# A change to a kernel

A Trainium2 kernel in raw Bass for eight cores. Each change is traced through the code before it is run; then its result is given, and at the end why.

## The inputs

From the reference program:

~~~python
kernel_name = 'mk_flamingo_gated_d1_seqx_r8_f29c62'
~~~

The reference program's inputs, by name, type and shape, before any split over the cores:

~~~text
x: float32 [16, 128, 128]
ctx_1024: float32 [16, 77, 128]
g_xattn: float32 [1]
g_ffn: float32 [1]
L0_xattn_Wq: float32 [128, 128]
L0_xattn_Wkv: float32 [128, 256]
L0_xattn_Wproj: float32 [128, 128]
L0_xattn_q_gamma: float32 [8]
L0_xattn_k_gamma: float32 [8]
L0_ffn_Wg: float32 [128, 8]
L0_ffn_bg: float32 [8]
L0_ffn_W1: float32 [8, 128, 512]
L0_ffn_b1: float32 [8, 512]
L0_ffn_W3: float32 [8, 128, 512]
L0_ffn_b3: float32 [8, 512]
L0_ffn_W2: float32 [8, 512, 128]
L0_ffn_b2: float32 [8, 128]
~~~

## The kernel

This version passes the check below.

~~~python
import numpy as np
import concourse.bass as bass
from concourse import mybir
from concourse.alu_op_type import AluOpType as ALU
from contextlib import ExitStack
CORES = 8
BATCHES = 16
NB = BATCHES // CORES
P = 128
D = 128
T = NB * P
HEADS = 16
HD = D // HEADS
KEYS = 77
KP = KEYS + 1
FF = 512
EXPERTS = 8
FB = FF // P
UNITS = EXPERTS * FB
EW = 3 * FF
SLOT = 32
ROWG = P // SLOT
BLK = HEADS // ROWG
VPITCH = SLOT + HD
NK = NB * KEYS
LN_EPS, RMS_EPS, TOP_EPS = 1e-5, 1e-6, 1e-6
PAIRS = UNITS // 2
EP = FB // 2
LAG = 3
FFB = 4
NCH = 2
A_COLS = dict(wq=D, wkv=2 * D, ctxT=NB * KP, xT=T)
B_COLS = dict(ident=P, gq=HD, gk=HD, bg=EXPERTS, iota=EXPERTS, sel_e=EXPERTS, wg=EXPERTS, b1=UNITS, b3=UNITS,
              b2=D, wp=D)
def places(cols):
    at, start = {}, 0
    for name, width in cols.items():
        at[name] = slice(start, start + width)
        start += width
    return at, start
A_AT, A_W = places(A_COLS)
B_AT, B_W = places(B_COLS)
KV_AT, XT_AT, WP_AT = A_AT["wkv"].start, A_AT["xT"].start, B_AT["wp"].start
ON_VECTOR = (1, 2)
EARLY = 3
WARM = dict(start=10, norm=4, large=4, ln=4, var=3, x2=6)
FIRST_STEPS, STEPS = 5, 3
ADDED = (6, 7, 9, 11, 13)
def piece(k):
    return slice(k * FF, (k + 1) * FF)
def build(nc, in_a, in_b, in_g, in_w, out):
    f32, f32r, u32 = mybir.dt.float32, mybir.dt.float32r, mybir.dt.uint32
    ACT, AX = mybir.ActivationFunctionType, mybir.AxisListType
    with ExitStack() as stack:
        def sb(name, shape, dt=f32):
            return stack.enter_context(nc.sbuf_tensor(name, shape, dt))
        def sem(name):
            return stack.enter_context(nc.semaphore(name))
        a_sb, b_sb = sb("a_sb", [P, A_W]), sb("b_sb", [P, WP_AT])
        xT, wq, wkv = (a_sb[:, A_AT[n]] for n in ("xT", "wq", "wkv"))
        ctxT = a_sb[:, A_AT["ctxT"]].rearrange("p (b t) -> p b t", b=NB)[:, :, 0:KEYS]
        ident, iota, gq, gk = (b_sb[:, B_AT[n]] for n in ("ident", "iota", "gq", "gk"))
        bg, wg = (b_sb[:, B_AT[n]] for n in ("bg", "wg"))
        wp_sb = sb("wp_sb", [P, D])
        wp = wp_sb[:, :]
        b1, b3 = (b_sb[:, B_AT[n]] for n in ("b1", "b3"))
        b2_twice = b_sb[0:2 * EXPERTS, B_AT["b2"]]
        sel_e_raw = b_sb[0:2 * EXPERTS, B_AT["sel_e"]]
        gates = sb("gates", [P, 2])
        w_raw = sb("w_raw", [P, EXPERTS, EW])
        w_hi, w_lo = sb("w_hi", [P, EXPERTS, 2 * FF], f32r), sb("w_lo", [P, EXPERTS, 2 * FF], f32r)
        sel_e = sb("sel_e", [2 * EXPERTS, EXPERTS], f32r)
        mean_w, eps_w = sb("mean_w", [P, P]), sb("eps_w", [P, P])
        center, head_w = sb("center", [P, P]), sb("head_w", [P, P])
        filler = sb("filler", [P, 2 * P], f32r)
        of_head, of_row, of_dim = sb("of_head", [P, HEADS]), sb("of_row", [P, BLK]), sb("of_dim", [P, HD])
        pick = sb("pick", [P, BLK], f32r)
        gam, gcol = sb("gam", [P, HD]), sb("gcol", [P, 1])
        wc, pad = sb("wc", [P, D]), sb("pad", [P, 1])
        bias_q, bias_k, bias_x = sb("bias_q", [P, 1]), sb("bias_k", [P, 1]), sb("bias_x", [P, 1])
        ksq, kln, ky, kt, ku, kg, kn = (sb(n, [P, NK]) for n in ("ksq", "kln", "ky", "kt", "ku", "kg", "kn"))
        xsq, qsq, qln, qy, qt, qu, qg, qS = (
            sb(n, [P, NB, P]) for n in ("xsq", "qsq", "qln", "qy", "qt", "qu", "qg", "qS"))
        kbd = sb("kbd", [P, NB, BLK, KEYS])
        m_t, mS = sb("m_t", [P, NB, P]), sb("mS", [P, NB, P], f32r)
        va, ones = sb("va", [KEYS, NB, ROWG, BLK * VPITCH]), sb("ones", [KEYS, BLK * VPITCH])
        probs = sb("probs", [KEYS, NB, ROWG, BLK * P])
        rden, oT = sb("rden", [P, NB, P]), sb("oT", [P, NB, P])
        wpg, wpc, wsum, wmean = sb("wpg", [P, D]), sb("wpc", [P, D]), sb("wsum", [P, 1]), sb("wmean", [P, 1])
        csq, cln, cy, ct, cu, cg = (sb(n, [P, NB, P]) for n in ("csq", "cln", "cy", "ct", "cu", "cg"))
        x2 = sb("x2", [P, NB, P])
        x2h, x2l = sb("x2h", [P, T], f32r), sb("x2l", [P, T], f32r)
        lg, ex, pr = (sb(n, [P, NB, EXPERTS]) for n in ("lg", "ex", "pr"))
        r4, s4 = sb("r4", [P, NB]), sb("s4", [P, NB])
        top, topi, topf = sb("top", [P, NB, 8]), sb("topi", [P, NB, 8], u32), sb("topf", [P, NB, 2])
        e12, cw = sb("e12", [P, NB, 2, EXPERTS]), sb("cw", [P, NB, EXPERTS])
        c_st = sb("c_st", [P, NB, 2 * EXPERTS], f32r)
        cT = sb("cT", [2 * EXPERTS, T], f32r)
        cbc = sb("cbc", [P, EXPERTS // 2, 2 * T])
        hf = sb("hf", [P, FFB, 2 * T])
        yt, acc = sb("yt", [P, 2, T]), sb("acc", [P, T])
        bank = [stack.enter_context(nc.psum_tensor(f"bank{i}", [P, 512], f32)) for i in range(8)]
        cm_ps, xc_ps, q_ps, k_ps = bank[0][:, 0:D], bank[7][:, 0:T], [bank[1][:, 0:P], bank[2][:, 0:P]], bank[3][:, 0:NK]
        msq_ps, msk_ps, v_ps = [bank[4][:, 0:P], bank[5][:, 0:P]], bank[6][:, 0:NK], bank[0][0:KEYS, 0:T]
        max_ps = [[bank[3], bank[6], bank[4], bank[7]], [bank[5], bank[3], bank[6], bank[5]]]
        mT_ps = bank[0][:, 0:P]
        score = [[bank[1], bank[2], bank[4], bank[7]], [bank[5], bank[3], bank[6], bank[0]]]
        o_ps = [bank[1][:, 0:P], bank[4][:, 0:P]]
        den_ps = [bank[1][:, P:2 * P], bank[2][:, 0:P]]
        c_ps, var_ps = [bank[7][:, 0:P], bank[5][:, 0:P]], [bank[1][:, 0:P], bank[3][:, 0:P]]
        x1_ps = bank[6][:, 0:T]
        lg_ps = bank[2][:, 0:NB * EXPERTS]
        cT_ps, base_ps = bank[3][0:2 * EXPERTS, 0:T], bank[3][:, 0:T]
        cbc_ps = [bank[2], bank[3]]
        up = [(bank[0], bank[1])[(t - (t > 2)) % 2] for t in range(PAIRS)]
        gate = [(bank[4], bank[5])[(t - (t > 2)) % 2] for t in range(PAIRS)]
        up[2], gate[2], up[PAIRS - 1], gate[PAIRS - 1] = bank[3], bank[7], bank[2], bank[3]
        y_ps = [bank[6 + e % 2][:, 0:T] for e in range(EXPERTS - 1)] + [up[PAIRS - 3][:, 0:T]]
        wq_in, kv_in, xT_in, id_in, b_in, wp_in, g_in, out_done = (
            sem(n) for n in ("wq_in", "kv_in", "xT_in", "id_in", "b_in", "wp_in", "g_in", "out_done"))
        w_in = [sem(f"w_in{e}") for e in range(EXPERTS)]
        hi_done = [sem(f"hi_done{e}") for e in range(EXPERTS)]
        lo_done = [sem(f"lo_done{e}") for e in range(EXPERTS)]
        init, pool_init, center_done, head_done, row_done, pick_done, sel_done, tanh_done = (
            sem(n) for n in ("init", "pool_init", "center_done", "head_done", "row_done", "pick_done", "sel_done",
                             "tanh_done"))
        dve_step = sem("dve_step")
        cm_full, wc_done, k_full, xc_full, q_full, v_full = (
            sem(n) for n in ("cm_full", "wc_done", "k_full", "xc_full", "q_full", "v_full"))
        ksq_done, xsq_done, qsq_done, v_done = (sem(n) for n in ("ksq_done", "xsq_done", "qsq_done", "v_done"))
        msk_full, msq_full = sem("msk_full"), sem("msq_full")
        kln_done, ky_done, kt_done, kg_done, ku_done, kn_done, kbd_done = (
            sem(n) for n in ("kln_done", "ky_done", "kt_done", "kg_done", "ku_done", "kn_done", "kbd_done"))
        kbd1_done = sem("kbd1_done")
        qln_done, qy_done, qt_done, qg_done, qu_done, qS_done = (
            sem(n) for n in ("qln_done", "qy_done", "qt_done", "qg_done", "qu_done", "qS_done"))
        max_full, max_done, mT_full = sem("max_full"), sem("max_done"), sem("mT_full")
        mS_done = [sem(f"mS_done{b}") for b in range(NB)]
        score_full, probs_done = sem("score_full"), sem("probs_done")
        den_full, o_full, rden_done, oT_done = (sem(n) for n in ("den_full", "o_full", "rden_done", "oT_done"))
        wpg_done, wpc_done = sem("wpg_done"), sem("wpc_done")
        c_full, csq_done, var_full, x1_full, x1_done = (
            sem(n) for n in ("c_full", "csq_done", "var_full", "x1_full", "x1_done"))
        cln_done, cy_done, ct_done, cg_done, cu_done, x2_done = (
            sem(n) for n in ("cln_done", "cy_done", "ct_done", "cg_done", "cu_done", "x2_done"))
        x2h_done, x2l_done, lg_full, lg_done, ex_done, route_step = (
            sem(n) for n in ("x2h_done", "x2l_done", "lg_full", "lg_done", "ex_done", "route_step"))
        cT_full, cT_done, base_full = (sem(n) for n in ("cT_full", "cT_done", "base_full"))
        up_full, gate_full, silu_done, h_done, down_done = (
            sem(n) for n in ("up_full", "gate_full", "silu_done", "h_done", "down_done"))
        cbc_full, cbc_done, y_read, acc_done, out_ready = (
            sem(n) for n in ("cbc_full", "cbc_done", "y_read", "acc_done", "out_ready"))
        ROUTED = 14
        block = stack.enter_context(nc.Block())
        def nth(b, j):
            return b * ROWG + j
        def rows(r):
            return slice(SLOT * r, SLOT * (r + 1))
        def cols(i):
            return slice(P * i, P * (i + 1))
        def before(t):
            return t - 3 if t in (3, 4) else t - 2
        @block.sync
        def _(sp):
            sp.dma_start(a_sb[:, 0:KV_AT], in_a[:, 0:KV_AT]).then_inc(wq_in, 16)
            sp.dma_start(a_sb[:, KV_AT:XT_AT], in_a[:, KV_AT:XT_AT]).then_inc(kv_in, 16)
            sp.dma_start(a_sb[:, XT_AT:A_W], in_a[:, XT_AT:A_W]).then_inc(xT_in, 16)
            for e in range(EXPERTS):
                sp.dma_start(w_raw[:, e, :], in_w[e, :, :]).then_inc(w_in[e], 16)
            sp.wait_ge(out_ready, NB)
            sp.dma_start(out, acc[:, :]).then_inc(out_done, 16)
            sp.wait_ge(out_done, 16)
        @block.gpsimd
        def _(pool):
            def split_lo(e, k):
                pool.wait_ge(hi_done[e], k + 1)
                s = piece(k)
                nc.gpsimd.tensor_tensor(w_lo[:, e, s], w_raw[:, e, s], w_hi[:, e, s].bitcast(f32),
                                        ALU.subtract).then_inc(lo_done[e], 1)
            nc.gpsimd.memset(m_t[:, :, :], 0.0).then_inc(pool_init, 1)
            nc.gpsimd.memset(va[:, :, :, :], 0.0).then_inc(pool_init, 1)
            nc.gpsimd.memset(ones[:, :], 0.0).then_inc(pool_init, 1)
            pool.wait_ge(pool_init, 3)
            nc.gpsimd.memset(ones[:, :].rearrange("p (i s) -> p i s", i=BLK)[:, :, 0:HD], 1.0).then_inc(pool_init, 1)
            pool.wait_ge(kn_done, 1)
            pool.wait_ge(row_done, 1)
            nc.gpsimd.tensor_tensor(kbd[:, 1, :, :], kn[:, KEYS:NK].unsqueeze(1).to_broadcast([P, BLK, KEYS]),
                                    of_row[:, :].unsqueeze(2).to_broadcast([P, BLK, KEYS]), ALU.mult).then_inc(kbd1_done, 1)
            for e in range(EXPERTS):
                if e == EARLY:
                    pool.wait_ge(x2l_done, NB)
                for k in range(NCH):
                    split_lo(e, k)
        @block.scalar
        def _(act):
            act.dma_start(b_sb[:, 0:P], in_b[:, 0:P]).then_inc(id_in, 16)
            act.dma_start(b_sb[:, P:WP_AT], in_b[:, P:WP_AT]).then_inc(b_in, 16)
            act.dma_start(gates[:, :], in_g).then_inc(g_in, 16)
            nc.scalar.preload_act_table_set("natural_log_exp_and_others")
            for i in range(BLK):
                act.dma_start(wp_sb[rows(i), :], in_b[:, WP_AT:B_W].rearrange("(r i d) c -> i r d c", r=ROWG, i=BLK)[i]
                              ).then_inc(wp_in, 16)
            def split_hi(e, k):
                act.wait_ge(w_in[e], 16)
                s = piece(k)
                nc.scalar.copy(w_hi[:, e, s], w_raw[:, e, s]).then_inc(hi_done[e], 1)
            act.wait_ge(k_full, 1)
            nc.scalar.activation(ksq[:, :], k_ps, ACT.Square).then_inc(ksq_done, 1)
            act.wait_ge(xc_full, 1)
            nc.scalar.activation(xsq[:, :, :].rearrange("p b t -> p (b t)"), xc_ps, ACT.Square).then_inc(xsq_done, 1)
            for b in range(NB):
                act.wait_ge(q_full, b + 1)
                nc.scalar.activation(qsq[:, b, :], q_ps[b], ACT.Square).then_inc(qsq_done, 1)
            act.wait_ge(init, 3)
            act.wait_ge(msk_full, 1)
            nc.scalar.activation(kln[:, :], msk_ps, ACT.Ln, bias=bias_k[:, 0:1]).then_inc(kln_done, 1)
            act.wait_ge(kln_done, 1)
            nc.scalar.activation(ky[:, :], kln[:, :], ACT.Exp, scale=-0.5).then_inc(ky_done, 1)
            act.wait_ge(ky_done, 1)
            nc.scalar.activation(kt[:, :], ky[:, :], ACT.Square).then_inc(kt_done, 1)
            for b in range(NB):
                act.wait_ge(msq_full, b + 1)
                nc.scalar.activation(qln[:, b, :], msq_ps[b], ACT.Ln, bias=bias_q[:, 0:1]).then_inc(qln_done, 1)
                act.wait_ge(qln_done, b + 1)
                nc.scalar.activation(qy[:, b, :], qln[:, b, :], ACT.Exp, scale=-0.5).then_inc(qy_done, 1)
                act.wait_ge(qy_done, b + 1)
                nc.scalar.activation(qt[:, b, :], qy[:, b, :], ACT.Square).then_inc(qt_done, 1)
            act.wait_ge(pool_init, 3)
            act.wait_ge(v_full, 1)
            for b in range(NB):
                nc.scalar.copy(va[:, b, :, :].rearrange("p i (r s) -> p r i s", r=ROWG)[:, :, :, 0:HD],
                               v_ps[:, cols(b)].rearrange("p (r i d) -> p r i d", r=ROWG, i=BLK)).then_inc(v_done, 1)
            nc.scalar.preload_act_table_set("exp_and_others")
            act.wait_ge(g_in, 16)
            nc.scalar.activation(gates[:, :], gates[:, :], ACT.Tanh).then_inc(tanh_done, 1)
            act.wait_ge(b_in, 16)
            nc.scalar.copy(sel_e[:, :], sel_e_raw).then_inc(sel_done, 1)
            for k in range(NCH):
                split_hi(0, k)
            act.wait_ge(mT_full, 1)
            nc.scalar.copy(mS[:, 0, :], mT_ps).then_inc(mS_done[0], 1)
            for b in range(NB):
                act.wait_ge(score_full, ROWG * (b + 1))
                for r in range(ROWG):
                    nc.scalar.activation(probs[:, b, r, :], score[b][r][0:KEYS, :], ACT.Exp).then_inc(probs_done, 1)
            def square(b):
                act.wait_ge(c_full, b + 1)
                nc.scalar.activation(csq[:, b, :], c_ps[b], ACT.Square).then_inc(csq_done, 1)
            def root(b):
                act.wait_ge(var_full, b + 1)
                nc.scalar.activation(cln[:, b, :], var_ps[b], ACT.Ln, bias=bias_x[:, 0:1]).then_inc(cln_done, 1)
                act.wait_ge(cln_done, b + 1)
                nc.scalar.activation(cy[:, b, :], cln[:, b, :], ACT.Exp, scale=-0.5).then_inc(cy_done, 1)
                act.wait_ge(cy_done, b + 1)
                nc.scalar.activation(ct[:, b, :], cy[:, b, :], ACT.Square).then_inc(ct_done, 1)
            def x2_high(b):
                act.wait_ge(x2_done, b + 1)
                nc.scalar.copy(x2h[:, cols(b)], x2[:, b, :]).then_inc(x2h_done, 1)
            square(0)
            nc.scalar.preload_act_table_set("natural_log_exp_and_others")
            root(0)
            square(1)
            x2_high(0)
            root(1)
            x2_high(1)
            act.wait_ge(lg_done, 1)
            nc.scalar.activation(ex[:, :, :], lg[:, :, :], ACT.Exp).then_inc(ex_done, 1)
            nc.scalar.preload_act_table_set("silu_and_others")
            def silu(t):
                act.wait_ge(up_full, t + 1)
                if t >= FFB:
                    act.wait_ge(down_done, t - FFB + 1)
                for k in range(2):
                    nc.scalar.activation(hf[:, t % FFB, k * T:(k + 1) * T], up[t][:, k * T:(k + 1) * T], ACT.Silu,
                                         bias=b1[:, 2 * t + k:2 * t + k + 1]).then_inc(silu_done, 1)
            def broadcast(g):
                act.wait_ge(cbc_full, g + 1)
                nc.scalar.copy(cbc[:, g, :], cbc_ps[g % 2][:, :]).then_inc(cbc_done, 1)
            late = [(e, k) for e in range(EARLY, EXPERTS) for k in range(NCH)]
            for t in range(PAIRS):
                silu(t)
                if t == 4:
                    act.wait_ge(cT_full, 1)
                    nc.scalar.copy(cT[:, :], cT_ps).then_inc(cT_done, 1)
                if 5 <= t < 5 + EXPERTS // 2:
                    broadcast(t - 5)
                if late:
                    split_hi(*late.pop(0))
        @block.vector
        def _(dve):
            ve = nc.vector
            steps = [0]
            def link(ins):
                steps[0] += 1
                ins.then_inc(dve_step, 1)
                dve.wait_ge(dve_step, steps[0])
            def hold():
                return ve.memset(pad[:, :], 0.0)
            ve.memset(filler[:, :].bitcast(f32), 1.0).then_inc(init, 1)
            ve.memset(mean_w[:, :], 1.0 / D).then_inc(init, 1)
            ve.memset(eps_w[:, :], RMS_EPS / D)
            ve.memset(bias_q[:, :], RMS_EPS * LN_EPS)
            ve.memset(bias_x[:, :], LN_EPS)
            ve.memset(bias_k[:, :], RMS_EPS).then_inc(init, 1)
            dve.wait_ge(id_in, 16)
            ve.tensor_scalar(center[:, :], ident, 1.0 / D, None, ALU.subtract).then_inc(center_done, 1)
            dve.wait_ge(cm_full, 1)
            ve.tensor_tensor(wc[:, :], wq, cm_ps, ALU.subtract).then_inc(wc_done, 1)
            link(ve.tensor_reduce(of_head[:, :], ident.rearrange("p (h d) -> p h d", d=HD), AX.X, ALU.add))
            ve.tensor_scalar(head_w[:, :].rearrange("p (h d) -> p h d", d=HD),
                             of_head[:, :].unsqueeze(2).to_broadcast([P, HEADS, HD]), 1.0 / HD, None,
                             ALU.mult).then_inc(head_done, 1)
            ve.tensor_reduce(of_row[:, :], of_head[:, :].rearrange("p (r i) -> p i r", i=BLK), AX.X,
                             ALU.add).then_inc(row_done, 1)
            ve.tensor_reduce(pick[:, :], ident.rearrange("p (r s) -> p s r", r=ROWG)[:, 0:BLK, :], AX.X,
                             ALU.max).then_inc(pick_done, 1)
            ve.tensor_reduce(of_dim[:, :], ident.rearrange("p (h d) -> p d h", d=HD), AX.X, ALU.add)
            dve.wait_ge(b_in, 16)
            link(ve.scalar_tensor_tensor(out=gam[:, :], in0=gk, scalar=-0.5 * float(HD) ** -0.5, in1=gq,
                                         op0=ALU.mult, op1=ALU.mult))
            link(ve.tensor_tensor(gam[:, :], gam[:, :], of_dim[:, :], ALU.mult))
            link(ve.tensor_reduce(gcol[:, :], gam[:, :], AX.X, ALU.add))
            dve.wait_ge(ky_done, 1)
            ve.scalar_tensor_tensor(out=kg[:, :], in0=k_ps, scalar=gcol[:, 0:1], in1=ky[:, :],
                                    op0=ALU.mult, op1=ALU.mult).then_inc(kg_done, 1)
            dve.wait_ge(kt_done, 1)
            ve.scalar_tensor_tensor(out=ku[:, :], in0=msk_ps, scalar=RMS_EPS, in1=kt[:, :],
                                    op0=ALU.add, op1=ALU.mult).then_inc(ku_done, 1)
            dve.wait_ge(ku_done, 1)
            ve.scalar_tensor_tensor(out=kn[:, :], in0=ku[:, :], scalar=-3.0, in1=kg[:, :],
                                    op0=ALU.add, op1=ALU.mult).then_inc(kn_done, 1)
            dve.wait_ge(kn_done, 1)
            ve.tensor_tensor(kbd[:, 0, :, :], kn[:, 0:KEYS].unsqueeze(1).to_broadcast([P, BLK, KEYS]),
                             of_row[:, :].unsqueeze(2).to_broadcast([P, BLK, KEYS]), ALU.mult).then_inc(kbd_done, 1)
            for b in range(NB):
                dve.wait_ge(qy_done, b + 1)
                ve.scalar_tensor_tensor(out=qg[:, b, :], in0=q_ps[b], scalar=-0.5, in1=qy[:, b, :],
                                        op0=ALU.mult, op1=ALU.mult).then_inc(qg_done, 1)
                dve.wait_ge(qt_done, b + 1)
                ve.scalar_tensor_tensor(out=qu[:, b, :], in0=msq_ps[b], scalar=RMS_EPS * LN_EPS, in1=qt[:, b, :],
                                        op0=ALU.add, op1=ALU.mult).then_inc(qu_done, 1)
                dve.wait_ge(qu_done, b + 1)
                ve.scalar_tensor_tensor(out=qS[:, b, :], in0=qu[:, b, :], scalar=-3.0, in1=qg[:, b, :],
                                        op0=ALU.add, op1=ALU.mult).then_inc(qS_done, 1)
            dve.wait_ge(pool_init, 1)
            for b in range(NB):
                for r in range(ROWG):
                    dve.wait_ge(max_full, nth(b, r) + 1)
                    ve.tensor_reduce(m_t[:, b, SLOT * r:SLOT * r + BLK],
                                     max_ps[b][r][:, 0:BLK * KEYS].rearrange("p (i t) -> p i t", i=BLK),
                                     AX.X, ALU.max, negate=True).then_inc(max_done, 1)
            dve.wait_ge(mT_full, 2)
            ve.tensor_copy(mS[:, 1, :], mT_ps).then_inc(mS_done[1], 1)
            for e in ON_VECTOR:
                dve.wait_ge(w_in[e], 16)
                for k in range(NCH):
                    ve.tensor_copy(w_hi[:, e, piece(k)], w_raw[:, e, piece(k)]).then_inc(hi_done[e], 1)
            dve.wait_ge(tanh_done, 1)
            dve.wait_ge(wp_in, 16 * BLK)
            ve.tensor_scalar(wpg[:, :], wp, gates[:, 0:1], None, ALU.mult).then_inc(wpg_done, 1)
            dve.wait_ge(wpg_done, 1)
            link(ve.tensor_reduce(wsum[:, :], wpg[:, :], AX.X, ALU.add))
            link(ve.tensor_scalar(wmean[:, :], wsum[:, :], 1.0 / D, None, ALU.mult))
            ve.tensor_scalar(wpc[:, :], wpg[:, :], wmean[:, 0:1], None, ALU.subtract).then_inc(wpc_done, 1)
            for b in range(NB):
                dve.wait_ge(den_full, b + 1)
                if b == 0:
                    dve.wait_ge(o_full, 1)
                ve.reciprocal(rden[:, b, :], den_ps[b]).then_inc(rden_done, 1)
                dve.wait_ge(rden_done, b + 1)
                dve.wait_ge(o_full, b + 1)
                ve.tensor_tensor(oT[:, b, :], o_ps[b], rden[:, b, :], ALU.mult).then_inc(oT_done, 1)
            def normed(b):
                dve.wait_ge(cy_done, b + 1)
                ve.scalar_tensor_tensor(out=cg[:, b, :], in0=c_ps[b], scalar=-0.5, in1=cy[:, b, :],
                                        op0=ALU.mult, op1=ALU.mult).then_inc(cg_done, 1)
                dve.wait_ge(ct_done, b + 1)
                ve.scalar_tensor_tensor(out=cu[:, b, :], in0=var_ps[b], scalar=LN_EPS, in1=ct[:, b, :],
                                        op0=ALU.add, op1=ALU.mult).then_inc(cu_done, 1)
                dve.wait_ge(cu_done, b + 1)
                dve.wait_ge(cg_done, b + 1)
                ve.scalar_tensor_tensor(out=x2[:, b, :], in0=cu[:, b, :], scalar=-3.0, in1=cg[:, b, :],
                                        op0=ALU.add, op1=ALU.mult).then_inc(x2_done, 1)
            def x2_low(b):
                dve.wait_ge(x2h_done, b + 1)
                ve.tensor_tensor(x2l[:, cols(b)], x2[:, b, :], x2h[:, cols(b)].bitcast(f32),
                                 ALU.subtract).then_inc(x2l_done, 1)
            normed(0)
            x2_low(0)
            normed(1)
            x2_low(1)
            dve.wait_ge(lg_full, NB)
            link(ve.tensor_tensor(lg[:, :, :], lg_ps.rearrange("p (b e) -> p b e", b=NB),
                                  bg.unsqueeze(1).to_broadcast([P, NB, EXPERTS]), ALU.add))
            link(ve.tensor_reduce(r4[:, :], lg[:, :, :], AX.X, ALU.max))
            ve.tensor_tensor(lg[:, :, :], lg[:, :, :], r4[:, :].unsqueeze(2).to_broadcast([P, NB, EXPERTS]),
                             ALU.subtract).then_inc(lg_done, 1)
            dve.wait_ge(x1_full, 1)
            ve.tensor_copy(acc[:, :], x1_ps).then_inc(x1_done, 1)
            routed = [0]
            def route(ins):
                routed[0] += 1
                ins.then_inc(route_step, 1)
            def wide(ap, n):
                return ap.unsqueeze(2).to_broadcast([P, NB, n])
            def each_batch(op):
                hold()
                for b in range(NB):
                    ins = op(b)
                return ins
            def after_exp():
                dve.wait_ge(ex_done, 1)
                return ve.tensor_reduce(s4[:, :], ex[:, :, :], AX.X, ALU.add)
            pairs = [P, NB, 2, EXPERTS]
            router = [
                after_exp,
                lambda: ve.reciprocal(r4[:, :], s4[:, :]),
                lambda: ve.tensor_tensor(pr[:, :, :], ex[:, :, :], wide(r4[:, :], EXPERTS), ALU.mult),
                lambda: each_batch(lambda b: ve.max(top[:, b, :], pr[:, b, :])),
                lambda: each_batch(lambda b: ve.max_index(topi[:, b, :], top[:, b, :], pr[:, b, :])),
                lambda: ve.tensor_copy(topf[:, :, :], topi[:, :, 0:2]),
                lambda: ve.scalar_tensor_tensor(out=s4[:, :], in0=top[:, :, 0], scalar=TOP_EPS, in1=top[:, :, 1],
                                                op0=ALU.add, op1=ALU.add),
                lambda: ve.reciprocal(r4[:, :], s4[:, :]),
                lambda: ve.scalar_tensor_tensor(out=top[:, :, 0:2], in0=top[:, :, 0:2], scalar=gates[:, 1:2],
                                                in1=wide(r4[:, :], 2), op0=ALU.mult, op1=ALU.mult),
                lambda: ve.tensor_tensor(e12[:, :, :, :], iota.unsqueeze(1).unsqueeze(1).to_broadcast(pairs),
                                         topf[:, :, :].unsqueeze(3).to_broadcast(pairs), ALU.is_equal),
                lambda: ve.tensor_tensor(e12[:, :, :, :], e12[:, :, :, :],
                                         top[:, :, 0:2].unsqueeze(3).to_broadcast(pairs), ALU.mult),
                lambda: ve.tensor_tensor(cw[:, :, :], e12[:, :, 0, :], e12[:, :, 1, :], ALU.add),
                lambda: ve.tensor_copy(c_st[:, :, 0:EXPERTS], cw[:, :, :]),
                lambda: ve.tensor_tensor(c_st[:, :, EXPERTS:2 * EXPERTS], cw[:, :, :],
                                         c_st[:, :, 0:EXPERTS].bitcast(f32), ALU.subtract),
            ]
            assert ROUTED == len(router)
            def router_steps(n):
                for _ in range(min(n, len(router))):
                    if routed[0]:
                        dve.wait_ge(route_step, routed[0])
                    route(router.pop(0)())
            def hidden(t):
                dve.wait_ge(gate_full, t + 1)
                for k in range(2):
                    dve.wait_ge(silu_done, 2 * t + k + 1)
                    s = slice(k * T, (k + 1) * T)
                    ve.scalar_tensor_tensor(out=hf[:, t % FFB, s], in0=gate[t][:, s],
                                            scalar=b3[:, 2 * t + k:2 * t + k + 1], in1=hf[:, t % FFB, s],
                                            op0=ALU.add, op1=ALU.mult).then_inc(h_done, 1)
                router_steps(STEPS)
            def weigh_last():
                dve.wait_ge(down_done, PAIRS)
                dve.wait_ge(acc_done, EXPERTS - 1)
                last, halves = (EXPERTS - 1) % 2, [cols(b) for b in range(NB)]
                for s in halves:
                    ve.tensor_tensor(yt[:, last, s], y_ps[-1][:, s], cbc[:, EXPERTS // 2 - 1, T:2 * T][:, s],
                                     ALU.mult).then_inc(y_read, 1)
                dve.wait_ge(acc_done, EXPERTS)
                for b, s in enumerate(halves):
                    dve.wait_ge(y_read, EXPERTS + b)
                    ve.tensor_tensor(acc[:, s], acc[:, s], yt[:, last, s], ALU.add).then_inc(out_ready, 1)
            def weigh(e):
                dve.wait_ge(down_done, EP * (e + 1))
                dve.wait_ge(cbc_done, e // 2 + 1)
                if e >= 2:
                    dve.wait_ge(acc_done, e)
                ve.tensor_tensor(yt[:, e % 2, :], y_ps[e], cbc[:, e // 2, e % 2 * T:(e % 2 + 1) * T],
                                 ALU.mult).then_inc(y_read, 1)
            def add(e):
                dve.wait_ge(y_read, e + 1)
                dve.wait_ge(acc_done, e + 1)
                ve.tensor_tensor(acc[:, :], acc[:, :], yt[:, e % 2, :], ALU.add).then_inc(acc_done, 1)
            router_steps(FIRST_STEPS)
            for t in range(PAIRS):
                hidden(t)
                if t == 5:
                    dve.wait_ge(base_full, 1)
                    dve.wait_ge(x1_done, 1)
                    ve.tensor_tensor(acc[:, :], base_ps, acc[:, :], ALU.add).then_inc(acc_done, 1)
                if t in ADDED:
                    weigh(ADDED.index(t))
                    add(ADDED.index(t))
            weigh(EXPERTS - 3)
            add(EXPERTS - 3)
            weigh(EXPERTS - 2)
            add(EXPERTS - 2)
            weigh_last()
        @block.tensor
        def _(pe):
            def three(dst, a_hi, a_lo, b_hi, b_lo, start=True, stop=True):
                nc.tensor.matmul(dst, a_hi, b_hi, start=start, stop=False)
                nc.tensor.matmul(dst, a_lo, b_hi, start=False, stop=False)
                return nc.tensor.matmul(dst, a_hi, b_lo, start=False, stop=stop)
            def mm(dst, a, b, start=True, stop=True, **more):
                return nc.tensor.matmul(dst, a, b, start=start, stop=stop, **more)
            def warm(n, into):
                for _ in range(n):
                    nc.tensor.matmul(into[:, 0:2 * P], filler[:, 0:P], filler[:, :], start=True, stop=True)
            pe.wait_ge(init, 3)
            warm(WARM["start"], bank[6])
            pe.wait_ge(wq_in, 16)
            mm(cm_ps, mean_w[:, :], wq).then_inc(cm_full, 1)
            pe.wait_ge(kv_in, 16)
            mm(k_ps, wkv[:, 0:D], ctxT).then_inc(k_full, 1)
            pe.wait_ge(xT_in, 16)
            pe.wait_ge(center_done, 1)
            mm(xc_ps, center[:, :], xT).then_inc(xc_full, 1)
            pe.wait_ge(wc_done, 1)
            for b in range(NB):
                mm(q_ps[b], wc[:, :], xT[:, cols(b)]).then_inc(q_full, 1)
            pe.wait_ge(head_done, 1)
            pe.wait_ge(ksq_done, 1)
            mm(msk_ps, head_w[:, :], ksq[:, :]).then_inc(msk_full, 1)
            pe.wait_ge(xsq_done, 1)
            for b in range(NB):
                mm(msq_ps[b], eps_w[:, :], xsq[:, b, :], stop=False)
                pe.wait_ge(qsq_done, b + 1)
                mm(msq_ps[b], head_w[:, :], qsq[:, b, :], start=False).then_inc(msq_full, 1)
            for b in range(NB):
                ins = mm(v_ps[:, cols(b)], ctxT[:, b, :], wkv[:, D:2 * D])
            ins.then_inc(v_full, 1)
            warm(WARM["norm"], bank[7])
            def largest(b, r):
                mm(max_ps[b][r][:, 0:BLK * KEYS], qS[rows(r), b, :],
                   kbd[rows(r), b, :, :].rearrange("p i t -> p (i t)")).then_inc(max_full, 1)
            def turn_max(b):
                nc.tensor.transpose(mT_ps, m_t[:, b, :], ident).then_inc(mT_full, 1)
            def scores(b):
                for i in range(BLK):
                    for r in range(ROWG):
                        mm(score[b][r][0:KEYS, cols(i)], kbd[rows(r), b, i, :], qS[rows(r), b, :],
                           start=(i == 0), stop=False, skip_group_check=True)
            def less_max(b):
                for i in range(BLK):
                    for r in range(ROWG):
                        ins = mm(score[b][r][0:KEYS, cols(i)],
                                 pick[rows(r), i:i + 1].to_broadcast([SLOT, KEYS]), mS[rows(r), b, :],
                                 start=False, stop=True, skip_group_check=True)
                        if i == BLK - 1:
                            ins.then_inc(score_full, 1)
            def weighted(b, r):
                for i in range(BLK):
                    ins = mm(o_ps[b][rows(i), :], va[:, b, i, rows(r)], probs[:, b, r, cols(i)],
                             start=(r == 0), stop=(r == ROWG - 1), skip_group_check=True)
                if r == ROWG - 1:
                    ins.then_inc(o_full, 1)
            def summed(b, r):
                for i in range(BLK):
                    ins = mm(den_ps[b][rows(i), :], ones[:, rows(r)], probs[:, b, r, cols(i)],
                             start=(r == 0 and b == 1), stop=(r == ROWG - 1), skip_group_check=True)
                if r == ROWG - 1:
                    ins.then_inc(den_full, 1)
            def centered(b):
                mm(c_ps[b], center[:, :], xT[:, cols(b)], stop=False)
                pe.wait_ge(oT_done, b + 1)
                pe.wait_ge(wpc_done, 1)
                mm(c_ps[b], wpc[:, :], oT[:, b, :], start=False).then_inc(c_full, 1)
            def variance(b):
                pe.wait_ge(csq_done, b + 1)
                mm(var_ps[b], mean_w[:, :], csq[:, b, :]).then_inc(var_full, 1)
            pe.wait_ge(kbd_done, 1)
            pe.wait_ge(qS_done, 1)
            for r in range(ROWG):
                largest(0, r)
            pe.wait_ge(kbd1_done, 1)
            pe.wait_ge(qS_done, 2)
            largest(1, 0)
            pe.wait_ge(v_done, NB)
            warm(WARM["large"], bank[0])
            pe.wait_ge(max_done, 1)
            largest(1, 1)
            pe.wait_ge(max_done, 2)
            largest(1, 2)
            pe.wait_ge(max_done, ROWG)
            turn_max(0)
            scores(0)
            pe.wait_ge(max_done, ROWG + 1)
            largest(1, 3)
            pe.wait_ge(pick_done, 1)
            pe.wait_ge(mS_done[0], 1)
            less_max(0)
            pe.wait_ge(max_done, 2 * ROWG)
            turn_max(1)
            pe.wait_ge(pool_init, 4)
            pe.wait_ge(probs_done, 1)
            weighted(0, 0)
            summed(0, 0)
            pe.wait_ge(mS_done[1], 1)
            scores(1)
            less_max(1)
            for r in range(1, ROWG):
                pe.wait_ge(probs_done, r + 1)
                weighted(0, r)
                summed(0, r)
            for r in range(ROWG):
                pe.wait_ge(probs_done, nth(1, r) + 1)
                summed(1, r)
                weighted(1, r)
                if r == 0:
                    centered(0)
            pe.wait_ge(wpg_done, 1)
            mm(x1_ps, ident, xT, stop=False)
            mm(x1_ps[:, cols(0)], wpg[:, :], oT[:, 0, :], start=False, stop=False)
            variance(0)
            warm(WARM["ln"], bank[0])
            centered(1)
            mm(x1_ps[:, cols(1)], wpg[:, :], oT[:, 1, :], start=False).then_inc(x1_full, 1)
            warm(WARM["var"], bank[0])
            variance(1)
            warm(WARM["x2"], bank[0])
            for b in range(NB):
                pe.wait_ge(x2_done, b + 1)
                mm(lg_ps[:, b * EXPERTS:(b + 1) * EXPERTS], x2[:, b, :], wg).then_inc(lg_full, 1)
            pe.wait_ge(x2h_done, NB)
            pe.wait_ge(x2l_done, NB)
            def up_gate(t):
                e = t // EP
                if t % EP == 0:
                    pe.wait_ge(hi_done[e], NCH)
                    pe.wait_ge(lo_done[e], NCH)
                for m, (dst, full) in enumerate(((up[t], up_full), (gate[t], gate_full))):
                    if t == PAIRS - 1:
                        pe.wait_ge(cbc_done, EXPERTS // 2)
                    elif t > 2:
                        pe.wait_ge(h_done if m else silu_done, 2 * before(t) + 2)
                    for k in range(2):
                        c = m * FF + (2 * (t % EP) + k) * P
                        ins = three(dst[:, k * T:(k + 1) * T], w_hi[:, e, c:c + P], w_lo[:, e, c:c + P],
                                    x2h[:, :], x2l[:, :])
                    ins.then_inc(full, 1)
            def down(t):
                e = t // EP
                if t == 0:
                    pe.wait_ge(x1_done, 1)
                if t % EP == 0 and e == EXPERTS - 1:
                    pe.wait_ge(silu_done, 2 * (PAIRS - 3) + 2)
                elif t % EP == 0 and e >= 2:
                    pe.wait_ge(y_read, e - 1)
                for k in range(2):
                    pe.wait_ge(h_done, 2 * t + k + 1)
                    f = 2 * (t % EP) + k
                    c = 2 * FF + f * P
                    ins = mm(y_ps[e], w_raw[:, e, c:c + P], hf[:, t % FFB, k * T:(k + 1) * T],
                             start=(f == 0), stop=(f == FB - 1))
                ins.then_inc(down_done, 1)
            def weights(g):
                for k in range(2):
                    ins = mm(cbc_ps[g % 2][:, k * T:(k + 1) * T],
                             sel_e[:, 2 * g + k:2 * g + k + 1].to_broadcast([2 * EXPERTS, P]), cT[:, :])
                ins.then_inc(cbc_full, 1)
            for t in range(LAG):
                up_gate(t)
            for t in range(PAIRS):
                if t == 2:
                    pe.wait_ge(route_step, ROUTED)
                    pe.wait_ge(silu_done, 6)
                    for b in range(NB):
                        ins = nc.tensor.transpose(cT_ps[:, cols(b)], c_st[:, b, :].bitcast(f32), ident)
                    ins.then_inc(cT_full, 1)
                if t + LAG < PAIRS - 1:
                    up_gate(t + LAG)
                if t + LAG == PAIRS - 2:
                    up_gate(PAIRS - 1)
                if t == 3:
                    pe.wait_ge(acc_done, 1)
                    weights(1)
                if t in (4, 5):
                    pe.wait_ge(cbc_done, t - 3)
                    weights(t - 2)
                down(t)
                if t == 2:
                    pe.wait_ge(cT_done, 1)
                    mm(base_ps, b2_twice, cT[:, :].bitcast(f32)).then_inc(base_full, 1)
                    pe.wait_ge(sel_done, 1)
                    weights(0)
_PROGRAM = {}
def program():
    if "nc" not in _PROGRAM:
        nc = bass.Bass("TRN2", target_bir_lowering=False)
        f32 = mybir.dt.float32
        shapes = {"in_a": (P, A_W), "in_b": (P, B_W), "in_g": (P, 2), "in_w": (EXPERTS, P, EW)}
        args = [nc.dram_tensor(n, s, f32, kind="ExternalInput").ap() for n, s in shapes.items()]
        out = nc.dram_tensor("out_T", (D, T), f32, kind="ExternalOutput").ap()
        build(nc, *args, out)
        _PROGRAM["nc"] = nc
    return _PROGRAM["nc"]
def kernel(x, ctx_1024, g_xattn, g_ffn, L0_xattn_Wq, L0_xattn_Wkv, L0_xattn_Wproj, L0_xattn_q_gamma,
           L0_xattn_k_gamma, L0_ffn_Wg, L0_ffn_bg, L0_ffn_W1, L0_ffn_b1, L0_ffn_W3, L0_ffn_b3, L0_ffn_W2, L0_ffn_b2):
    from concourse.bass_utils import run_bass_kernel_spmd
    x, ctx = np.asarray(x), np.asarray(ctx_1024)
    def rows(a, n=P):
        return np.repeat(np.asarray(a).reshape(1, -1), n, axis=0)
    def tall(a):
        a = np.asarray(a)
        return np.concatenate([a, np.zeros((P - a.shape[0], a.shape[1]), np.float32)], axis=0)
    def blocks(a):
        return np.asarray(a).reshape(UNITS, P).T
    def turned(a):
        return a.transpose(2, 0, 1).reshape(D, -1)
    sel_e = np.concatenate([np.eye(EXPERTS, dtype=np.float32)] * 2, axis=0)
    keys = np.concatenate([ctx, ctx[:, KEYS - 1:]], axis=1)
    weights = np.concatenate([np.asarray(L0_ffn_W1), np.asarray(L0_ffn_W3),
                              np.asarray(L0_ffn_W2).reshape(EXPERTS, FB, P, D).transpose(0, 2, 1, 3)
                              .reshape(EXPERTS, P, FF)], axis=2)
    in_maps = []
    for c in range(CORES):
        mine = slice(NB * c, NB * (c + 1))
        a = dict(xT=turned(x[mine]), ctxT=turned(keys[mine]), wq=np.asarray(L0_xattn_Wq), wkv=np.asarray(L0_xattn_Wkv))
        b = dict(x=x[mine].transpose(1, 0, 2).reshape(P, T), ident=np.eye(P, dtype=np.float32),
                 gq=rows(L0_xattn_q_gamma), gk=rows(L0_xattn_k_gamma),
                 bg=rows(L0_ffn_bg),
                 iota=rows(np.arange(EXPERTS, dtype=np.float32)), wg=np.asarray(L0_ffn_Wg), b1=blocks(L0_ffn_b1),
                 b3=blocks(L0_ffn_b3), sel_e=tall(sel_e), wp=np.asarray(L0_xattn_Wproj),
                 b2=tall(np.concatenate([np.asarray(L0_ffn_b2)] * 2, axis=0)))
        in_maps.append({"in_a": np.ascontiguousarray(np.concatenate([a[n] for n in A_COLS], axis=1)),
                        "in_b": np.ascontiguousarray(np.concatenate([b[n] for n in B_COLS], axis=1)),
                        "in_g": np.concatenate([rows(g_xattn), rows(g_ffn)], axis=1), "in_w": weights})
    r = run_bass_kernel_spmd(program(), in_maps, core_ids=list(range(CORES)))
    outs = [r.results[c]["out_T"].reshape(D, NB, P).transpose(1, 2, 0) for c in range(CORES)]
    return np.ascontiguousarray(np.concatenate(outs, axis=0))
~~~

## The check

Each version is built for the chip and then run in the instruction-level simulator with its race detector on. The run must end, and the outputs must be finite and agree with the reference within bounds. A version can fail by a data race, a semaphore race, a deadlock, NaN or inf, wrong values, a read of memory that it has not written, or a refusal by the build. The simulator fills memory that was never written with NaN and refuses most reads of bytes that still belong to an earlier tile.

## Change 1, to the kernel above

~~~diff
--- before.py
+++ after.py
@@ -650,28 +650,33 @@
                 ins.then_inc(cbc_full, 1)
             for t in range(LAG):
                 up_gate(t)
-            for t in range(PAIRS):
-                if t == 2:
-                    pe.wait_ge(route_step, ROUTED)
-                    pe.wait_ge(silu_done, 6)
-                    for b in range(NB):
-                        ins = nc.tensor.transpose(cT_ps[:, cols(b)], c_st[:, b, :].bitcast(f32), ident)
-                    ins.then_inc(cT_full, 1)
-                if t + LAG < PAIRS - 1:
-                    up_gate(t + LAG)
-                if t + LAG == PAIRS - 2:
-                    up_gate(PAIRS - 1)
-                if t == 3:
+            def turn_weights():
+                pe.wait_ge(route_step, ROUTED)
+                pe.wait_ge(silu_done, 6)
+                for b in range(NB):
+                    ins = nc.tensor.transpose(cT_ps[:, cols(b)], c_st[:, b, :].bitcast(f32), ident)
+                ins.then_inc(cT_full, 1)
+            def bias_out():
+                pe.wait_ge(cT_done, 1)
+                mm(base_ps, b2_twice, cT[:, :].bitcast(f32)).then_inc(base_full, 1)
+            for e in range(EXPERTS):
+                if e == 1:
+                    turn_weights()
+                if e + 1 < EXPERTS:
+                    for k in range(EP):
+                        if EP * (e + 1) + k >= LAG:
+                            up_gate(EP * (e + 1) + k)
+                if e == 2:
                     pe.wait_ge(acc_done, 1)
                     weights(1)
-                if t in (4, 5):
-                    pe.wait_ge(cbc_done, t - 3)
-                    weights(t - 2)
-                down(t)
-                if t == 2:
-                    pe.wait_ge(cT_done, 1)
-                    mm(base_ps, b2_twice, cT[:, :].bitcast(f32)).then_inc(base_full, 1)
+                if e in (3, 4):
+                    pe.wait_ge(cbc_done, e - 2)
+                    weights(e - 1)
+                for k in range(EP):
+                    down(EP * e + k)
+                if e == 1:
                     pe.wait_ge(sel_done, 1)
+                    bias_out()
                     weights(0)
 _PROGRAM = {}
 def program():
~~~

### Trace

1. The diff, in order, all of it on the tensor queue.
 - The block guarded by `t == 2` becomes `turn_weights()`: waits on `route_step` and `silu_done`, two transposes into bank 3, increment of `cT_full`.
 - The base matmul becomes `bias_out()`: waits on `cT_done`, writes bank 3, increments `base_full`.
 - The loop over `t` becomes a loop over `e`. At trip e it issues `up_gate(2e+2)` and `up_gate(2e+3)` (pair 2 is skipped because of LAG), then the `weights` calls, then `down(2e)` and `down(2e+1)`.
 - `weights(1)` moves to e == 2, `weights(2)` to e == 3, `weights(3)` to e == 4. `sel_done`, `bias_out` and `weights(0)` come at the end of e == 1.
 - The special early `up_gate(PAIRS - 1)` goes.
 No buffer, shape or semaphore is new.

2. Constants: UNITS = 32, PAIRS = 16, EP = 2, LAG = 3, FFB = 4. Scalar and vector queues are unchanged. On scalar the order is `silu(t)`, then at t == 4 the `cT` copy, then `if 5 <= t < 5 + EXPERTS // 2: broadcast(t - 5)`, then a `split_hi`. So `broadcast(0..3)` follow `silu(5)`, `silu(6)`, `silu(7)`, `silu(8)`. Each `silu` adds 2 to `silu_done`; each `hidden` adds 2 to `h_done`.

3. First trip, e = 0. Pairs 0, 1, 2 are already issued. `up_gate(3)` uses before(3) = 0, so `silu_done` 2 and `h_done` 2; both come from pair 0. `down(0)` waits `x1_done` and `h_done` 1, 2; `down(1)` waits 3, 4. All of these depend only on issued pairs. The trip completes.

4. Trip e = 1. Can `turn_weights` be met? Router steps run 5 at the start and 3 after each of hidden(0), hidden(1), hidden(2): 5 + 9 = 14 = ROUTED. `silu_done` 6 needs silu(0..2). Bank 3 held `up[2]`, read by silu(2), so the transposes land after that read. `up_gate(4)`: before(4) = 1, values 4 and 4. `up_gate(5)`: before(5) = 3, values 8 and 8, from silu(3) and hidden(3). Both are met.

5. Does `down(2)` race with the read of `gate[2]`? Its output `y_ps[1]` is bank 7, which is `gate[2]`, and its own first wait, `h_done` 5, covers only half 0 of hidden(2). However `route_step` 14 needs steps that vector issues after both halves, and `up_gate(5)` waits `h_done` 8 ahead of it. Both orderings precede `down(2)`, so the bank is free.

6. `bias_out` after `down(3)`: `cT_done` comes after silu(4), which needs `up_full` 5 (`up_gate(4)` issued) and `down_done` 1. It is met, and bank 3 is overwritten only after the copy has read it. `weights(0)` writes bank 2, whose earlier user `lg_ps` was consumed before the router ran. Then `cbc_full` is 1.

7. Trip e = 2. `up_gate(6)`: before = 4, values 10 and 10. `up_gate(7)`: before = 5, values 12 and 12; silu(5) needs `down_done` 2, hidden(5) needs silu(5). Neither needs broadcast(0). `acc_done` 1 comes on vector after hidden(5) and `base_full`, already issued. `weights(1)` then writes bank 3 after the base read. `down(4)` waits `y_read` 1, from weigh(0) after hidden(6); that needs silu(6), which sits behind broadcast(0) with `cbc_full` 1 available. It is met.

8. Trip e = 3. `up_gate(8)`: before = 6, values 14 and 14; met. `up_gate(9)`: before = 7, values 16 and 16. silu(7) follows broadcast(1), which waits `cbc_full` 2, given by `weights(1)` at e = 2. hidden(7) follows weigh(0) and add(0), with `down_done` 2 and `cbc_done` 1 available. Then `pe.wait_ge(cbc_done, e - 2)` is 1, `weights(2)` raises `cbc_full` to 3. `down(6)` waits `y_read` 2, from weigh(1) after hidden(7), needing `down_done` 4. It is met.

9. Trip e = 4. The weights for pairs 10 and 11 (expert 5) come from `split_hi` calls after silu(4) and silu(5), so the `hi_done[5]` and `lo_done[5]` waits can close. `up_gate(10)`: before = 8, `silu_done` 18. silu(8) follows broadcast(2), which has `cbc_full` 3. `h_done` 18 needs hidden(8); vector's work after hidden(7) is weigh(1), whose needs are met. This one closes.

10. `up_gate(11)`: before(11) = 9, so `pe.wait_ge(h_done if m else silu_done, 2 * before(t) + 2)` asks `silu_done` 20 at m = 0. Can silu(9) have run? On scalar, after silu(8) (`silu_done` 18) the loop body at t = 8 still satisfies `5 <= t < 9` and runs `broadcast(3)`, whose first line is `act.wait_ge(cbc_full, g + 1)`, that is 4. Only four increments of `cbc_full` exist, one per `weights(g)`; three have been issued. The fourth is `weights(3)`, at `if e in (3, 4):` with e = 4, which the text places after the inner loop holding `up_gate(11)`.

11. So the tensor queue waits for `silu_done` 20, which only silu(9) can supply, on a scalar queue that waits for `cbc_full` 4. That comes from a matmul later in the same tensor queue. Waits hold each queue in program order, so neither advances. Could other increments raise `silu_done`? Only the two activations in `silu` name it. The old order issued `up_gate(8)` immediately ahead of `weights(3)`, with a wait of 14, so this edge did not arise there.

12. The places after it: the move of `up_gate(15)` and the final downs lie past the stalled trip and are never reached. Vector stalls in `hidden(9)` for `silu_done` 19. The output transfer waits `out_ready` 2 and never starts.

13. Weighing: banks 2, 3 and 7 are protected up to the stall, and no earlier race appeared in steps 3 to 9. The cycle in steps 10 and 11 depends on program order and counts alone, so it should happen on every schedule. The forecast is a deadlock at trip e = 4, between the wait in `up_gate(11)` and `broadcast(3)`.

Verdict before the run: it deadlocks (chance of passing: 2 in 100).

### Result

The version deadlocked.

~~~text
DeadlockException: Deadlock detected!
simulate(): machine quiescent with 5 timeline(s) still parked — deadlock:
  Core 0: ACT waits for PE, PE waits for ACT.
  Core 0: ACT is stuck at I-245 (EventSemaphore, just before kernel.py:278): cbc_full (Sem205) is 3 and must be >= 4. PE I-1030 (Matmult, kernel.py:495) would add 1, but comes 16 instructions after I-1014, where PE is stuck.
  Core 0: PE is stuck at I-1014 (EventSemaphore, just before kernel.py:491): silu_done (Sem202) is 18 and must be >= 20. ACT I-251 (Activation, kernel.py:274) would add 1, but comes 6 instructions after I-245, where ACT is stuck; 13 more instructions would add to it.
  Core 0: PL is stuck at I-99 (EventSemaphore, just before kernel.py:178): hi_done7 (Sem123) is 0 and must be >= 1. ACT I-248 (TensorCopy, kernel.py:206) would add 1, but comes 3 instructions after I-245, where ACT is stuck; 1 more instruction would add to it.
  Core 0: SP is stuck at I-57 (EventSemaphore, just before kernel.py:171): out_ready (Sem209) is 0 and must be >= 2. DVE I-563 (TensorTensor, kernel.py:461) would add 1, but comes 75 instructions after I-488, where DVE is stuck; 1 more instruction would add to it.
  Core 0: DVE is stuck at I-488 (EventSemaphore, just before kernel.py:447): silu_done (Sem202) is 18 and must be >= 19. ACT I-251 (Activation, kernel.py:274) would add 1, but comes 6 instructions after I-245, where ACT is stuck; 13 more instructions would add to it.
~~~

## Trying a fix

Steps 10 and 11 found this cycle: PE is stuck at I-1014 with silu_done 18 of 20, and ACT at I-245 with cbc_full 3 of 4. A repair can issue weights(3) before up_gate(11); moving the e in (3, 4) block ahead of the inner loop does that.

~~~diff
--- before.py
+++ after.py
@@ -663,4 +663,7 @@
                 if e == 1:
                     turn_weights()
+                if e in (3, 4):
+                    pe.wait_ge(cbc_done, e - 2)
+                    weights(e - 1)
                 if e + 1 < EXPERTS:
                     for k in range(EP):
@@ -670,7 +673,4 @@
                     pe.wait_ge(acc_done, 1)
                     weights(1)
-                if e in (3, 4):
-                    pe.wait_ge(cbc_done, e - 2)
-                    weights(e - 1)
                 for k in range(EP):
                     down(EP * e + k)
~~~

At e = 4 the moved wait asks cbc_done 2, which broadcast(1) gives after silu(6) with cbc_full 2 already issued. weights(3) then frees broadcast(3), silu(9) and up_gate(11). The same wait keeps the bank 3 overwrite behind its read. The new risk lies in the trips the deadlock hid: up_gate(15) waits cbc_done 4, down(12) waits y_read 5, down(14) waits silu_done 28. Each has its source issued earlier, so a pass is likely. Chance of passing: 93 in 100.

The patched version passed the check.

The pass confirms that the counts close on every trip, including those that the deadlock hid; the patched version was not run on a chip. The patch cures the fault and keeps the grouping by expert. The order of the try is not the only repair: moving `broadcast(3)` behind silu(9) on the scalar queue would break this cycle too. `up_gate(8)` and `up_gate(10)` now stand behind `cbc_done` waits of 1 and 2. Trip e = 3 had no stall, and no run tested the move at e = 4 alone.

## Why change 1 failed

A wait at the head of a queue holds all that follows it, so a producer must be issued ahead of any wait that its consumer can meet only after taking that producer. In the first kernel `up_gate(8)`, whose wait is 14, came just before `weights(3)`, and silu(6) could meet it before any wait for that matmul. A chip would hang too, since both waits are real semaphore waits.

The trace in hindsight. The forecast of a deadlock was right, and steps 10 and 11 decided it. The message confirms their two pairs of counts, and also step 12: `hidden(9)` waits for `silu_done` 19, and the output transfer for `out_ready` 2.

Three counts used on the way hold: `before(8)` is 6, giving 14; 5 + 9 router steps make 14; expert 5's splits follow silu(4) and silu(5). The stall at `silu_done` 18 shows that the earlier trips could advance.

The failing version never reached `up_gate(15)` or the final downs. The patched version did, with those lines unchanged, and passed.

To carry over. When one engine's instructions are regrouped, list for each producer the waits newly ahead of it, and check that those counts can be reached before the consumer queue passes its own wait on that producer.
